# GNN edge message passing followed by shared and routed expert feed-forward layer

A Trainium2 kernel in raw Bass, and a series of changes to it. Each change is traced through the code, then its result is given.

The kernel normalizes node rows, stores them to `xn_d`, and then processes edges in NG groups, with two buffers each for edge attributes (`es`) and gathered source rows (`xs`). For each group DVE forms path products in SUB parts; PE sums them by destination window in PSUM, ACT evicts and re-evicts the sums around a transpose, and PE selects by path coefficient and places the result on node rows in banks BM onward. Extra passes under `nmax > 0` cover groups in which a quarter's destinations span more than one window. A second normalization feeds two shared experts and routed experts, whose rows are gathered, multiplied and scattered by item. Engines are ordered by explicit semaphores: counters such as `part_ok`, `part_used` and `ev_ok` between engines, and per-buffer counts such as `e_in` and `x_in` for DMAs.

## The inputs

The reference program's inputs, by name, type and shape:

~~~text
x: float32 [625, 512]
src: int32 [20000]
dst: int32 [20000]
edge_attr_512: float32 [20000, 512]
L0_gnn_path_coeffs: float32 [64]
L0_gnn_path_indices: int32 [64, 3]
L0_ffn_Wr: float32 [512, 64]
L0_ffn_sWg: float32 [2, 512, 512]
L0_ffn_sWu: float32 [2, 512, 512]
L0_ffn_sWd: float32 [2, 512, 512]
L0_ffn_Wg: float32 [64, 512, 512]
L0_ffn_Wu: float32 [64, 512, 512]
L0_ffn_Wd: float32 [64, 512, 512]
~~~

## The kernel

This version passes the check below. Parts that the changes do not touch are left out, as marked.

~~~python
import concourse.bass as bass
from concourse import mybir
ALU = mybir.AluOpType
ACT = mybir.ActivationFunctionType
AX = mybir.AxisListType
F32 = mybir.dt.float32
I32 = mybir.dt.int32
U32 = mybir.dt.uint32
RMAX = bass.bass_isa.ReduceOp.max
ds = bass.ds
def gnn_moe(nc, x, src, dst, edge_attr, path_coeffs, path_indices, w_router,
            s_gate, s_up, s_down, w_gate, w_up, w_down, out):
    sync, act, pool, pe, dve = nc.sync, nc.scalar, nc.gpsimd, nc.tensor, nc.vector
    N, D = x.shape
    NE_EDGES = src.shape[0]
    NP_PATHS = path_coeffs.shape[0]
    EXT = 32
    NSEG = D // EXT
    E = w_router.shape[1]
    F = w_gate.shape[2]
    TOPK = 6
    EPS = 1e-5
    P = 128
    BP = 125
    NB = N // BP
    KT = D // P
    FT = F // P
    QW = 4
    CW = 4
    EC = QW * CW
    GE = P * EC
    QE = GE // QW
    NG = -(-NE_EDGES // GE)
    NR = NG * QW
    SHORT = NE_EDGES - (NG - 1) * GE
    FQ, REST = divmod(SHORT, QE)
    EC0 = CW * FQ + 1
    WIN = P // QW
    MAXJ = (N - 1) // WIN
    PPQ = P // EXT
    NFT = NP_PATHS // PPQ
    PARTS = 4
    PP = NP_PATHS // PARTS
    HP = PP // 2
    SUB = 2 * PARTS
    FPP = NFT // PARTS
    TA, TC = 64, 32
    TB = TA + TC
    UG = EXT // FPP
    CAP = -(-N // TB) * TB
    MAXB = CAP // TB
    KA = 5
    YR = 8
    OFF = 8192
    LOW, HIGH = -3e38, 3e38
    MAXC = -(-(E + N * TOPK // TB) // 4) * 4
    TCR = MAXC + 4
    assert UG * PP == P and UG * NSEG == P
    NPAIR = N * TOPK
    LPP = -(-(E * CAP + TB) // P)
# ... lines 61 to 63 left out
    def sb(name, shape, dt=F32):
        return nc.alloc_sbuf_tensor(name, shape, dt)
    ident = sb("ident", [P, P])
    X = sb("X", [BP, NB, D])
    WSZ = 2 * KT * F + FT * D
    GSZ = EC * D
    PSZ = EC * HP * EXT
    R_H = 4 * WSZ
    R_HT = R_H + NB * D
    R_HID = R_HT + KT * N
    R_N = R_HID + 2 * FT * BP
    R_PR = 4 * GSZ
    BIG = R_PR + 2 * PSZ
# ... lines 77 to 81 left out
    def weights_in(mem, o):
        gu = mem[:, o:o + 2 * KT * F].rearrange("p (w k f) -> p w k f", w=2, k=KT)
        d = mem[:, o + 2 * KT * F:o + WSZ].rearrange("p (j d) -> p j d", j=FT)
        return gu, d
    def weights(slot):
        return weights_in(ring, slot * WSZ)
# ... lines 88 to 90 left out
    H = hmem[0:BP, :].rearrange("p (b d) -> p b d", b=NB)
# ... lines 92 to 95 left out
    O_EV = 2 * EC * WIN
    O_PL = O_EV + 3 * D
    O_HID = NB * TOPK * E
# ... lines 99 to 108 left out
    def later(parts, size, dt=F32):
        o = at[0]
        at[0] += size
        assert at[0] <= BIG - R_N
        v = nodes[0:parts, o:o + size]
        return v if dt is F32 else v.bitcast(dt)
# ... lines 115 to 122 left out
    def for_lists(parts, size):
        o = at_list[0]
        at_list[0] += size
        assert at_list[0] <= R_N
        return big[0:parts, o:o + size]
# ... lines 128 to 156 left out
    def until_products(parts, size, dt=F32):
        o = at_tmp[0]
        at_tmp[0] += size
        assert at_tmp[0] <= BIG
        v = big[0:parts, o:o + size]
        return v if dt is F32 else v.bitcast(dt)
# ... lines 163 to 210 left out
    ps = nc.alloc_psum_tensor("ps", [P, 8 * 512], F32)
    def bank(k, n=512):
        return ps[:, 512 * k:512 * k + n]
    xn_d = nc.dram_tensor("xn_d", [N, D], F32).ap()
    h_d = nc.dram_tensor("h_d", [N, D], F32).ap()
    pair_d = nc.dram_tensor("pair_d", [P * LPP, 4], I32).ap()
    y_d = nc.dram_tensor("y_d", [(N + P - BP) * YR, D], F32).ap()
    ct_d = nc.dram_tensor("ct_d", [TCR, 4], I32).ap()
    def sem(name):
        return nc.alloc_semaphore(name)
    class Count:
        def __init__(self, eng, name):
            self.eng, self.sem, self.n = eng, sem(name), 0
        def __call__(self, ins):
            self.n += 1
            ins.then_inc(self.sem, 1)
            return self.n
        def own(self):
            self.eng.wait_ge(self.sem, self.n)
    V, A, G, T = Count(dve, "dve_n"), Count(act, "act_n"), Count(pool, "pool_n"), Count(pe, "pe_n")
    def VV(ins):
        V(ins)
        V.own()
    def after(eng, c, n=None):
        eng.wait_ge(c.sem, c.n if n is None else n)
    ticks, pe_ticks = sem("pool_ticks"), sem("pe_ticks")
    def pool_ready():
        pool.sem_inc(ticks, 1)
    def pe_ready():
        pe.sem_inc(pe_ticks, 1)
    def load(eng, name, *pairs, strided=False):
        s = sem(name)
        for o, i in pairs:
            eng.dma_start(o, i, allow_slow_non_contiguous=strided).then_inc(s, 16)
        return s, 16 * len(pairs)
    def rows(pairs_of):
        cut = BP // 16 * 16
        return [pairs_of(slice(0, cut)), pairs_of(slice(cut, BP))]
    e_in = [sem(f"e_in{k}") for k in (0, 1)]
    x_in = [sem(f"x_in{k}") for k in (0, 1)]
    def load_edges(s, first, until=None, quarters=range(QW), short=False):
        for h in quarters:
            if until is not None:
                sync.wait_ge(part_ok, until + 2 * h)
            if short and h == FQ:
                sync.dma_start(es[s][0:REST, CW * FQ, :], edge_attr[FQ * QE:SHORT, :]).then_inc(e_in[s], 16)
            else:
                sync.dma_start(es[s][:, CW * h:CW * (h + 1), :].rearrange("p r d -> p (r d)"),
                               edge_attr[ds(first + QE * h, QE), :].rearrange("(p r) d -> p (r d)", r=CW)
                               ).then_inc(e_in[s], 16)
    PER = 3
    def gather_sources(s, table, c0, until=None, chunks=EC):
        for c in range(chunks):
            if until is not None and c % PER == 0:
                pool.wait_ge(part_ok, until + c // PER)
            pool.indirect_dma_start(xs[s][:, c, :], None, xn_d[:, :],
                                    bass.IndirectOffsetOnAxis(ap=table[:, c0 + c:c0 + c + 1], axis=0)
                                    ).then_inc(x_in[s], 16)
    s_x, n_x = load(sync, "ld_x", *rows(lambda r: (X[r, :, :], x.rearrange("(b p) d -> p b d", p=BP)[r])))
    g_src = G(pool.memset(src_r[0:QW, :], 0))
    G(pool.memset(ident[:, :], 0.0))
    G(pool.memset(ones[:, :], 1.0))
    G.own()
    G(pool.affine_select(out=ident[:, :], in_=ident[:, :], compare_op=ALU.not_equal, fill=1.0,
                         base=0, pattern=[[-1, P]], channel_multiplier=1))
    G(pool.affine_select(out=tri[:, :], in_=ones[:, :], compare_op=ALU.is_gt, fill=0.0,
                         base=0, pattern=[[1, P]], channel_multiplier=-1))
    G(pool.iota(iotaw[:, :], pattern=[[1, N]], base=0, channel_multiplier=0,
                allow_small_or_imprecise_dtypes=True))
    G(pool.iota(woff[:, :], pattern=[[WIN, MAXJ + 1]], base=0, channel_multiplier=0,
                allow_small_or_imprecise_dtypes=True))
    G(pool.iota(steps[:, :], pattern=[[WIN, MAXJ]], base=WIN, channel_multiplier=0,
                allow_small_or_imprecise_dtypes=True))
    G(pool.iota(gtab[:, :], pattern=[[GE, NG]], base=SHORT - GE, channel_multiplier=0))
    G(pool.memset(es[0][:, CW * FQ, :], 0.0))
    G(pool.iota(lane_i[:, :], pattern=[[1, 1]], base=0, channel_multiplier=1))
    G(pool.iota(quart_i[:, :], pattern=[[0, P]], base=0, channel_multiplier=1))
    G(pool.iota(quarter[:, :], pattern=[[1, QW], [0, WIN]], base=0, channel_multiplier=0,
                allow_small_or_imprecise_dtypes=True))
    G(pool.affine_select(out=lo_of[:, :], in_=ones[0:NR, 0:NG], compare_op=ALU.is_ge, fill=0.0,
                         base=0, pattern=[[-QW, NG]], channel_multiplier=1))
    G(pool.iota(ioe[:, :], pattern=[[1, E]], base=0, channel_multiplier=0,
                allow_small_or_imprecise_dtypes=True))
    G(pool.iota(tcol[:, :], pattern=[[1, 1]], base=0, channel_multiplier=1,
                allow_small_or_imprecise_dtypes=True))
    G(pool.iota(segi[:, :], pattern=[[-PP, UG], [0, NSEG]], base=P, channel_multiplier=1))
    G(pool.iota(segm[:, :], pattern=[[0, UG], [1, NSEG]], base=1, channel_multiplier=0,
                allow_small_or_imprecise_dtypes=True))
    pay4 = pay[:, :, :]
    G(pool.iota(pay4[:, :, 0].rearrange("p (b k) -> p b k", b=NB), pattern=[[BP, NB], [0, TOPK]],
# ... lines 301 to 316 left out
    def by_lane(r):
        return r[FQ:QW, :].rearrange("g (p r) -> g p r", r=CW)[:, 0:REST, 0]
# ... lines 319 to 321 left out
    def load_ends(name, r, ends):
        return load(act, name,
                    (r[QW:NR, :], ends[SHORT:NE_EDGES].rearrange("(g e) -> g e", e=QE)),
                    (r[0:FQ, :], ends[0:FQ * QE].rearrange("(g e) -> g e", e=QE)),
                    (by_lane(r), ends[FQ * QE:SHORT].rearrange("(g e) -> g e", g=1)), strided=True)
    s_src, n_src = load_ends("ld_src", src_r, src)
    s_dst, n_dst = load_ends("ld_dst", dst_r, dst)
    s_pi, n_pi = load(act, "ld_paths", (praw[:, :], path_indices.rearrange("(a n) c -> a (n c)", a=1)))
    cview = path_coeffs.rearrange("(t q) -> q t", q=PP)
    iview = path_indices.rearrange("(t q) c -> q t c", q=PP)
    pairs = []
    for qq in range(PARTS):
        pairs.append((cof[:, qq:qq + 1], cview[:, qq:qq + 1].unsqueeze(0).broadcast_to([UG, PP, 1])))
        pairs.append((i3i[:, qq:qq + 1], iview[:, qq, 2:3].unsqueeze(0).broadcast_to([UG, PP, 1])))
    s_co, n_co = load(sync, "ld_coef", *pairs, strided=True)
    s_wr, n_wr = load(act, "ld_router", (wr[:, :, :], w_router.rearrange("(p k) e -> p k e", k=KT)))
    act.wait_ge(G.sem, g_const)
    s_zero, n_zero = load(act, "fill_rows", (y_d[N * YR:, :], es[0][TC:TC + (P - BP) * YR, CW * FQ, :]))
    s_fill, n_fill = load(act, "fill_pairs", (pair_d.rearrange("(p r) c -> p r c", r=LPP), fill[:, :, :]))
    def layer_norm(dst_of, make_block=None):
        for b in range(NB):
            if make_block:
                make_block(b)
            V(dve.bn_stats(bn6[:, b, :], X[:, b, :]))
        V.own()
        for b in range(NB):
            V(dve.bn_aggr(mv[:, b, :], bn6[:, b, :]))
        V.own()
        var, ve, r0, r1, tmp = mv[:, :, 1], st[:, 0, :], st[:, 1, :], st[:, 2, :], st[:, 3, :]
        VV(dve.tensor_scalar(ve, var, EPS, None, ALU.add))
        after(act, V)
        A(act.activation(r0, ve, ACT.Sqrt))
        after(dve, A)
        VV(dve.reciprocal(r1, r0))
        VV(dve.tensor_tensor(tmp, r1, r1, ALU.mult))
        VV(dve.tensor_tensor(tmp, tmp, ve, ALU.mult))
        VV(dve.tensor_scalar(tmp, tmp, -0.5, 1.5, ALU.mult, ALU.add))
        VV(dve.tensor_tensor(r1, r1, tmp, ALU.mult))
        done = []
        for b in range(NB):
            done.append(V(dve.tensor_scalar(dst_of(b), X[:, b, :], mv[:, b, 0:1], r1[:, b:b + 1],
                                            ALU.subtract, ALU.mult)))
        return done
    sync.wait_ge(s_x, n_x)
    sync.wait_ge(G.sem, g_const)
    load_edges(0, 0, quarters=range(2), short=True)
    def store_rows(eng, name, b0, b1):
        return load(eng, name, *rows(lambda r: (xn_d.rearrange("(b p) d -> p b d", p=BP)[r, b0:b1], xn[r, b0:b1])))
    dve.wait_ge(s_x, n_x)
    ln1 = layer_norm(lambda b: xn[:, b, :])
    act.wait_ge(V.sem, ln1[2])
    s_xa, n_xa = store_rows(act, "st_xn_a", 0, 3)
    sync.wait_ge(V.sem, ln1[NB - 1])
    s_xb, n_xb = store_rows(sync, "st_xn_b", 3, NB)
    after(dve, G, g_const)
    dve.wait_ge(s_src, n_src)
    VV(dve.tensor_copy(src_q, src_r))
    v_src = V.n
    after(pe, G, g_const)
    after(pe, V, v_src)
    for r in range(CW):
        ins = pe.transpose(bank(0)[:, NR * r:NR * (r + 1)],
                           src_q.rearrange("g (p r) -> g r p", r=CW)[:, r, :], ident[0:NR, 0:NR])
    t_src = T(ins)
    dve.wait_ge(s_dst, n_dst)
# ... lines 387 to 432 left out
    for qq in range(PARTS):
        V(dve.tensor_scalar(sel[:, qq, :], segm[:, :], i3f[:, qq:qq + 1], cof[:, qq:qq + 1],
                            ALU.is_equal, ALU.mult))
    VV(dve.tensor_scalar(half[:, 0:1], tcol[:, :], float(TA), None, ALU.is_ge))
    VV(dve.tensor_scalar(half[:, 1:2], tcol[:, :], float(TC), None, ALU.is_ge))
    VV(dve.scalar_tensor_tensor(half[:, 1:2], tcol[:, :], float(2 * TC), half[:, 1:2], ALU.is_ge, ALU.add))
    VV(dve.scalar_tensor_tensor(half[:, 1:2], tcol[:, :], float(3 * TC), half[:, 1:2], ALU.is_ge, ALU.add))
    for k, m in ((0, 2.0), (1, 4.0)):
        V(dve.tensor_scalar(halfm[:, k:k + 1], half[:, k:k + 1], YR * OFF * m, None, ALU.add))
    for o in (bank(2), bank(7)):
        V(dve.memset(o, 0.0))
    v_sel = V.n
    def rows_stored(eng):
        eng.wait_ge(s_xa, n_xa)
        eng.wait_ge(s_xb, n_xb)
    rows_stored(sync)
    load_edges(0, 0, quarters=range(2, QW), short=True)
    sync.wait_ge(x_in[0], 16 * EC0)
    sync.wait_ge(s_zero, n_zero)
    load_edges(1, SHORT)
    after(pool, V, v_idx)
    rows_stored(pool)
    gather_sources(0, idx, 0, chunks=EC0)
    gather_sources(1, idx, EC)
    for eng in (sync, act, pool, pe, dve):
        eng.wait_ge(V.sem, v_tab)
    nmax = nc.values_load(ntab[0:1, 0:1], min_val=0, max_val=MAXJ)
    part_ok = sem("part_ok")
    part_used = sem("part_used")
    oh_ab, oh_ok = sem("oh_ab"), sem("oh_ok")
    pl_ab, place_ok = sem("pl_ab"), sem("place_ok")
    ev_ok, tp_ok, evt_ok, sel_ok, sum_ok = (sem(n) for n in ("ev_ok", "tp_ok", "evt_ok", "sel_ok", "sum_ok"))
    put_ok = sem("put_ok")
    more_ok, idxx_ok, added_ok = sem("more_ok"), sem("idxx_ok"), sem("added_ok")
    regs = [[dve.alloc_register(f"off{k}_{m}") for m in range(2 * HP)] for k in (0, 1)]
    BA, BS, BM = 0, 2, 3
    def edge_bank(qq):
        return bank(BA + qq % 2)
    def at(t, *of):
        return isinstance(t, int) and t in of
    def one_hots(t, s, bias, c0=0, c1=EC, chunks=EC):
        if c0 == 0 and not at(t, 0, 1):
            act.wait_ge(part_used, SUB * t - SUB)
        for c in range(c0, min(c1, chunks)):
            ins = act.activation(onehot[s][:, c, :], iotaw[:, 0:WIN], ACT.Abs, bias=bias(c))
        if c1 < chunks:
            return
        ins.then_inc(oh_ab, 1)
        act.wait_ge(oh_ab, t + 1)
        act.activation(onehot[s][:, 0:chunks, :], onehot[s][:, 0:chunks, :], ACT.Relu, scale=-1.0,
                       bias=ones[:, 0:1]).then_inc(oh_ok, 1)
    def place_rows(t, bias):
        if not at(t, 0):
            act.wait_ge(put_ok, NB * t)
        act.activation(place, iotaw[:, :], ACT.Abs, bias=bias).then_inc(pl_ab, 1)
        act.wait_ge(pl_ab, t + 1)
        act.activation(place, place, ACT.Relu, scale=-1.0, bias=ones[:, 0:1]).then_inc(place_ok, 1)
    def products(t, s, edges, sources, chunks=EC):
        for k in range(SUB):
            rg = regs[k % 2]
            dve.load(rg, offs[0:1, 2 * HP * k:2 * HP * (k + 1)])
            if k == 0:
                dve.wait_ge(e_in[s], edges)
                dve.wait_ge(x_in[s], sources)
            if k > 1 or not at(t, 0):
                dve.wait_ge(part_used, SUB * t + k - 1)
            for p in range(HP):
                o1 = dve.snap(rg[2 * p], min_val=0, max_val=D - EXT)
                o2 = dve.snap(rg[2 * p + 1], min_val=0, max_val=D - EXT)
                ins = dve.tensor_tensor(pr[k % 2][:, 0:chunks, EXT * p:EXT * (p + 1)],
                                        xs[s][:, 0:chunks, ds(o1, EXT)], es[s][:, 0:chunks, ds(o2, EXT)], ALU.mult)
                if p == HP - 1:
                    ins.then_inc(part_ok, 1)
                if k <= EC // PER and (p % PER == PER - 1 or p == HP - 1):
                    dve.memset(opening[:, PER * k + p // PER:PER * k + p // PER + 1], 0.0)
    def contract(t, s, k, chunks=EC):
        h0 = HP * EXT * (k % 2)
        pe.wait_ge(part_ok, SUB * t + k + 1)
        if k == 0:
            pe.wait_ge(oh_ok, t + 1)
        if k % 2 == 0 and (k > 2 or not at(t, 0)):
            pe.wait_ge(evt_ok, PARTS * t + k // 2 - 1)
        for r in range(CW):
            for h in range(QW):
                if CW * h + r >= chunks:
                    continue
                ins = pe.matmul(edge_bank(k // 2)[WIN * h:WIN * (h + 1), h0:h0 + HP * EXT],
                                onehot[s][:, CW * h + r, :], pr[k % 2][:, CW * h + r, :], start=r == 0,
                                stop=r == min(CW, chunks - CW * h) - 1)
        ins.then_inc(part_used, 1)
    def evict(t, qq):
        act.wait_ge(part_used, SUB * t + 2 * qq + 2)
        if qq > 0 or not at(t, 0):
            act.wait_ge(tp_ok, PARTS * t + qq)
        act.activation(ev.rearrange("p (u q) -> p u q", q=PP),
                       edge_bank(qq).rearrange("p (q u) -> p u q", q=PP), ACT.Copy).then_inc(ev_ok, 1)
    def turn(t, qq):
        pe.wait_ge(ev_ok, PARTS * t + qq + 1)
        for f in range(FPP):
            ins = pe.transpose(edge_bank(qq)[:, P * f:P * (f + 1)], ev[:, P * f:P * (f + 1)], ident[:, :])
        ins.then_inc(tp_ok, 1)
    def evict_turned(t, qq):
        act.wait_ge(tp_ok, PARTS * t + qq + 1)
        if qq > 0 or not at(t, 0):
            act.wait_ge(sel_ok, PARTS * t + qq)
        act.activation(evT, edge_bank(qq), ACT.Copy).then_inc(evt_ok, 1)
    def select(t, qq):
        pe.wait_ge(evt_ok, PARTS * t + qq + 1)
        if qq == 0 and not at(t, 0):
            pe.wait_ge(sum_ok, t)
        for f in range(FPP):
            ins = pe.matmul(bank(BS)[:, P * f:P * (f + 1)], evT[:, P * f:P * (f + 1)], sel[:, qq, :],
                            start=qq == 0 and f == 0, stop=qq == PARTS - 1 and f == FPP - 1)
        ins.then_inc(sel_ok, 1)
    def evict_sums(t):
        act.wait_ge(sel_ok, PARTS * t + PARTS)
        if not at(t, 0):
            act.wait_ge(put_ok, NB * t)
        act.activation(sums, bank(BS), ACT.Copy).then_inc(sum_ok, 1)
    def put(t, blocks, start=False, stop=False):
        pe.wait_ge(sum_ok, t + 1)
        pe.wait_ge(place_ok, t + 1)
        for b in blocks:
            pe.matmul(bank(BM + b)[0:BP, :], place[:, BP * b:BP * (b + 1)], sums,
                      start=start, stop=stop).then_inc(put_ok, 1)
    def add_block(b):
        xv = X[:, b, :].rearrange("p (i u) -> p i u", u=EXT)
        return dve.tensor_tensor(xv, xv, bank(BM + b)[0:BP, :].rearrange("p (u i) -> p i u", u=EXT), ALU.add)
    after(act, V, v_win)
    after(act, G, g_const)
    one_hots(0, 0, lambda c: wdst[:, c:c + 1], chunks=EC0)
    rows_stored(dve)
    dve.wait_ge(s_fill, n_fill)
    after(dve, V, v_sel)
    after(pe, V, v_sel)
    for t in range(NG):
        s = t % 2
        if 0 < t < NG - 1:
            load_edges(1 - s, SHORT + t * GE, SUB * t)
            gather_sources(1 - s, idx, EC * (t + 1), SUB * t)
        chunks = EC if t else EC0
        products(t, s, 16 * QW * (t // 2 + 1), 16 * EC * (t // 2) + 16 * (EC if s else EC0), chunks)
        for k in range(SUB):
            contract(t, s, k, chunks)
            q = PARTS * t + k // 2 - 1
            if q >= 0 and k % 2 == 0:
                turn(q // PARTS, q % PARTS)
                evict_turned(q // PARTS, q % PARTS)
            if q >= 0 and k % 2 == 1:
                select(q // PARTS, q % PARTS)
            if k % 2 == 1:
                evict(t, k // 2)
            if t > 0 and k == 1:
                evict_sums(t - 1)
            if t > 0 and 2 <= k < 2 + NB:
                put(t - 1, range(k - 2, k - 1), start=t == 1)
            if t + 1 < NG and 2 <= k < 6:
                one_hots(t + 1, 1 - s, lambda c: wdst[:, EC * (t + 1) + c:EC * (t + 1) + c + 1],
                         CW * (k - 2), CW * (k - 1))
            if k == SUB - 1:
                place_rows(t, nrow[:, t:t + 1])
    turn(NG - 1, PARTS - 1)
    evict_turned(NG - 1, PARTS - 1)
    select(NG - 1, PARTS - 1)
    evict_sums(NG - 1)
    put(NG - 1, range(NB), stop=True)
    gu_in = [sem(f"gu_in{k}") for k in range(4)]
    d_in = [sem(f"d_in{k}") for k in range(4)]
    def load_shared(e, gu, d):
        return load(sync, f"ld_shared{e}",
                    (gu[:, 0], s_gate[e].rearrange("(p k) f -> p k f", k=KT)),
                    (gu[:, 1], s_up[e].rearrange("(p k) f -> p k f", k=KT)),
                    (d, s_down[e].rearrange("(j p) d -> p j d", p=P)))
    def load_gate_up(e, k):
        gu, d = weights(k)
        for o, i in ((gu[:, 0], w_gate), (gu[:, 1], w_up)):
            sync.dma_start(o, i[ds(e, 1), :, :].rearrange("a (p k) f -> p (a k) f", k=KT)).then_inc(gu_in[k], 16)
    def load_down(e, k):
        gu, d = weights(k)
        sync.dma_start(d.rearrange("p (h m) d -> p h (m d)", m=2),
                       w_down[ds(e, 1), :, :].rearrange("a (h p m) d -> p (a h) (m d)", p=P, m=2)
                       ).then_inc(d_in[k], 16)
    def load_expert(e, k):
        load_gate_up(e, k)
        load_down(e, k)
    for t in range(2):
        sync.wait_ge(part_ok, SUB * (NG - 1) + 3 * t)
        load_gate_up(t, t)
        sync.wait_ge(part_ok, SUB * (NG - 1) + 3 * t + 2)
        load_down(t, t)
    dve.nop().then_inc(added_ok, 1)
    def more_item(j, g, first, chunks):
        x = j * NG + g
        t = x + NG
        c0 = g * EC
        load_edges(1, first, short=chunks < EC)
        pool.wait_ge(part_ok, SUB * t)
        pool_ready()
        pool.tensor_copy(idxx[:, :], idx[:, ds(c0, EC)]).then_inc(idxx_ok, 1)
        pool.wait_ge(idxx_ok, x + 1)
        pool_ready()
        gather_sources(1, idxx, 0, chunks=chunks)
        dve.wait_ge(added_ok, NB * x + NB + 1)
        dve.tensor_scalar(wdx[:, :], wdst[:, ds(c0, EC)], woff[:, ds(j + 1, 1)], None, ALU.add)
        dve.tensor_scalar(nrx[:, :], nrow[:, ds(g, 1)], woff[:, ds(j + 1, 1)], None, ALU.subtract
                          ).then_inc(more_ok, 1)
        products(t, 1, 16 * QW * (NG // 2 + x + 1),
                 16 * EC * (NG // 2) + 16 * EC0 + j * (16 * EC0 + 16 * EC * (NG - 1)) + 16 * EC * g, chunks)
        act.wait_ge(more_ok, x + 1)
        one_hots(t, 1, lambda c: wdx[:, c:c + 1], chunks=chunks)
        place_rows(t, nrx[:, :])
        for qq in range(PARTS):
            contract(t, 1, 2 * qq, chunks)
            contract(t, 1, 2 * qq + 1, chunks)
            evict(t, qq)
            turn(t, qq)
            evict_turned(t, qq)
            select(t, qq)
        evict_sums(t)
        pe.wait_ge(added_ok, NB * x + NB + 1)
        put(t, range(NB), start=True, stop=True)
        dve.wait_ge(put_ok, NB * t + NB)
        for b in range(NB):
            add_block(b).then_inc(added_ok, 1)
    none_left = sem("none_left")
    with nc.If(nmax > 0):
        dve.wait_ge(put_ok, NB * NG)
        for b in range(NB):
            add_block(b).then_inc(added_ok, 1)
        with nc.Fori(0, nmax) as j:
            sync.wait_ge(part_ok, SUB * (j * NG + NG))
            more_item(j, 0, 0, EC0)
            with nc.Fori(1, NG) as g:
                first = sync.value_load(gtab[0:1, ds(g, 1)], min_val=0, max_val=NE_EDGES - GE)
                sync.wait_ge(part_ok, SUB * (j * NG + g + NG))
                more_item(j, g, first, EC)
        for b in range(NB):
            dve.memset(bank(BM + b), 0.0).then_inc(none_left, 1)
        dve.wait_ge(none_left, NB)
    nparts = nmax * (NG * SUB) + NG * SUB
    y_out = [sem(f"y_out{s}") for s in range(4)]
    pool.wait_ge(s_fill, n_fill)
    for s in range(4):
        for k in (0, 1):
            pool.dma_start(none[s][k:k + 1, :], src[0:4].unsqueeze(0)).then_inc(y_out[s], 16)
    sync.wait_ge(part_used, nparts)
    shw = [load_shared(0, *shared)]
    load_expert(2, 2)
    def add_messages(b):
        dve.wait_ge(put_ok, NB * (NG - 1) + b + 1)
        VV(add_block(b))
    ln2 = layer_norm(lambda b: H[:, b, :], add_messages)
    V(dve.tensor_scalar(lin[:, 0, :], st[:, 2, :], 1.0, None, ALU.add))
# ... lines 686 to 690 left out
    BC, BEU, BT, BEG, BH, BY = 2, 3, 4, 5, 6, 7
    QF = E // 4
# ... lines 693 to 722 left out
    UPS = 8
    v_spread = {}
    UP = [(w, j, k) for w in (0, 1) for j in range(FT) for k in range(KT)]
    def shared_up_part(u, og, ou, n0, n1):
        b = u % NB
        for w, j, k in UP[n0:n1]:
            ins = pe.matmul(bank((og, ou)[w])[:, BP * j:BP * (j + 1)], shared[0][:, w, k, P * j:P * (j + 1)],
                            hT[:, k, BP * b:BP * (b + 1)], start=k == 0, stop=k == KT - 1)
        if n1 == len(UP):
            ins.then_inc(ge_ok, 1)
    def shared_up(u, og, ou, lag=1):
        if u % NB == 0:
            pe.wait_ge(*shw[u // NB])
        if u in v_spread:
            after(pe, V, v_spread[u])
        pe.wait_ge(he_ok, u + lag)
        shared_up_part(u, og, ou, 0, len(UP))
    def shared_hidden(u, og, ou):
        if u == 0:
            act.wait_ge(s_h, n_h)
        act.wait_ge(ge_ok, u + 1)
        act.wait_ge(he_ok, u + 1)
        act.activation(sg_e, bank(og)[:, 0:FT * BP], ACT.Silu).then_inc(se_ok, 1)
        dve.wait_ge(se_ok, u + 1)
        dve.wait_ge(de_ok, u + 1)
        dve.tensor_tensor(hids, sg_e, bank(ou)[:, 0:FT * BP], ALU.mult).then_inc(he_ok, 1)
    def shared_down(u, o, stop=True):
        pe.wait_ge(he_ok, u + 2)
        pe.wait_ge(ye_ok, u + 1 if o == BEG else u)
        for j in range(FT):
            ins = pe.matmul(bank(o)[0:BP, :], hids[:, BP * j:BP * (j + 1)], shared[1][:, j, :],
                            start=j == 0, stop=stop and j == FT - 1)
        ins.then_inc(de_ok, 1)
    def shared_add(u, o):
        b = u % NB
        dve.wait_ge(de_ok, u + 2)
        dve.wait_ge(ye_ok, u + 1)
        if u == 0:
            after(dve, A, a_x)
        dve.tensor_tensor(X[:, b, :], X[:, b, :], bank(o)[0:BP, :], ALU.add).then_inc(ye_ok, 1)
    def keep_clock(n):
        for _ in range(n):
            pe.matmul(bank(BC), weights(0)[0][:, 0, 0, 0:P], weights(0)[0][:, 0, 0, :], start=True, stop=True)
    def route(b):
        after(pe, A, a_ht[b])
        if b > 2:
            after(pe, A, a_lg[b - 3])
        for k in range(KT):
            ins = pe.matmul(lg[b], hT[:, k, BP * b:BP * (b + 1)], wr[:, k, :], start=k == 0, stop=k == KT - 1)
        T(ins)
        after(act, T)
        A(act.activation(lgs[:, b, 0:E], lg[b], ACT.Copy))
        a_lg.append(A.n)
# ... lines 776 to 778 left out
    act.activation(wmax[0:1, 0:1], ones[0:1, 0:1], ACT.Exp)
    pe.wait_ge(s_wr, n_wr)
    pe.wait_ge(gu_in[0], 32)
    keep_clock(4)
# ... lines 783 to 851 left out
    C = 1 + 2 * TOPK
    def mark(e):
        if e >= 2:
            after(dve, T, t_list[e - 2])
        V(dve.tensor_tensor(oneh[e % 2], iotaw[0:BP, 1:1 + TB].unsqueeze(1).broadcast_to([BP, NB, TB]),
                            rkm[:, :, e:e + 1].broadcast_to([BP, NB, TB]), ALU.is_equal))
        v_mark[e] = V.n
    def pick(e, o):
        after(pe, V, v_mark[e])
        for b in range(NB):
            ins = pe.matmul(o, oneh[e % 2][:, b, :], vals[:, b, :], start=b == 0, stop=b == NB - 1)
        t_list[e] = T(ins)
    FILL = (7, 10, 14, 17, 19)
# ... lines 865 to 894 left out
    def sums_of(k):
        if k >= 2:
            dve.wait_ge(en_ok, k - 1)
        VV(dve.tensor_tensor(hot, idxf[:, :, k:k + 1].broadcast_to([BP, NB, E]),
                             ioe[0:BP, :].unsqueeze(1).broadcast_to([BP, NB, E]), ALU.is_equal))
        VV(dve.tensor_tensor(lgs[:, :, 0:E], hot, rk, ALU.mult))
        V(dve.tensor_tensor(entry[k % 2][:, :, 0, :], hot, codes[:, :, k:k + 1].broadcast_to([BP, NB, E]), ALU.mult))
        V(dve.tensor_tensor(entry[k % 2][:, :, 1, :], hot, vals[:, :, 1 + k:2 + k].broadcast_to([BP, NB, E]), ALU.mult))
        VV(dve.tensor_reduce(desf3[:, :, k], lgs[:, :, 0:E], axis=AX.X, op=ALU.add))
        VV(dve.scalar_tensor_tensor(rank6[:, :, k], idxf[:, :, k], -float(CAP), desf3[:, :, k], ALU.mult, ALU.add))
    def ranks(k):
        VV(dve.tensor_tensor(oneh[k % 2], iotaw[0:BP, 0:TB].unsqueeze(1).broadcast_to([BP, NB, TB]),
                             rank6[:, :, k:k + 1].broadcast_to([BP, NB, TB]), ALU.is_equal))
        v_entry[k] = V.n
    def entries(k):
        sums_of(k)
        ranks(k)
    def enter(k):
        after(pe, V, v_entry[k])
        for b in range(NB):
            ins = pe.matmul(table, oneh[k % 2][:, b, :], entry[k % 2][:, b].rearrange("p w e -> p (w e)"),
                            start=k == 0 and b == 0, stop=k == TOPK - 1 and b == NB - 1)
        ins.then_inc(en_ok, 1)
    def take_table():
        dve.wait_ge(en_ok, TOPK)
        V(dve.tensor_copy(two, table.rearrange("p (w e) -> p w e", w=2)))
        VV(dve.tensor_scalar(idx_1[:, KA:E], table[:, KA:E], float(YR * OFF), None, ALU.add))
        VV(dve.tensor_single_scalar(idx_1[:, KA:E], idx_1[:, KA:E], 3, op=ALU.logical_shift_right))
        return V.n
    def early_pairs(e0, e1):
# ... lines 925 to 935 left out
        return V.n
    def spread(ready, e0, e1, of):
        n = e1 - e0
        o = bank(BEU)
# ... lines 940 to 953 left out
    def pairs_out(first, end):
        for m in range(first, end):
            pool.indirect_dma_start(pair_d[:, :], bass.IndirectOffsetOnAxis(ap=desi[:, m:m + 1], axis=0),
                                    pay[:, m, :], None).then_inc(s_pair, 16)
    def has_more(eng, t):
        flag = mrow[0:1, t:t + 1] if isinstance(t, int) else crow[0:1, ds(4 * t + 2, 1)]
        return eng.value_load(flag, min_val=0, max_val=1) > 0
    def gather(s, t, at_):
        def rows_of(n):
            if isinstance(t, int):
                row = idx_1[0:n, t:t + 1]
            else:
                row = gi[s][0:n, 0:1]
            pool.indirect_dma_start(xg[s][0:n], None, h_d[:, :],
                                    bass.IndirectOffsetOnAxis(ap=row, axis=0),
                                    bounds_check=N - 1, oob_is_err=False).then_inc(g_in[s], 16)
# ... lines 970 to 992 left out
        load_down(t, t % 4)
        if t == 38:
            sync.wait_ge(de_ok, NB + 1)
            shw.append(load_shared(1, *shared))
    def transpose_rows(t, s, gathered):
        k2 = s % 2
        pe.wait_ge(g_in[s], gathered)
        pe.wait_ge(xt_ok, t + 2)
        for k in range(KT):
            ins = pe.transpose(bank(BT)[:, TB * k:TB * (k + 1)],
                               xg[s].rearrange("p (q k) -> p k q", k=KT)[:, k, :], ident[0:TB, 0:TB])
        ins.then_inc(tr_ok, 1)
        act.wait_ge(tr_ok, t + 1)
        act.wait_ge(gu_ok, t + 1)
        act.activation(xgT[k2], bank(BT)[:, 0:KT * TB].rearrange("p (k n) -> p k n", k=KT),
                       ACT.Copy).then_inc(xt_ok, 1)
    def scatter(t, s, at_):
        more = has_more(pool, t)
        pool.wait_ge(y_ok, t + 2)
        pool_ready()
        def row_of(k):
            return sia[:, k, t:t + 1] if isinstance(t, int) else si[s][:, k:k + 1]
        def rows_out(k, w):
            pool.indirect_dma_start(y_d.rearrange("r (h d) -> (r h) d", d=w),
                                    bass.IndirectOffsetOnAxis(ap=row_of(k), axis=0),
                                    yb[s][:, k * D // 2:k * D // 2 + w], None,
                                    bounds_check=N * YR * D // w - 1, oob_is_err=False
                                    ).then_inc(y_out[s], 16)
# ... lines 1021 to 1025 left out
    def gate_up_item(t, s, loads):
# ... lines 1027 to 1037 left out
        W = F // 4
# ... lines 1039 to 1046 left out
        W = F // 2
# ... lines 1048 to 1054 left out
        act.wait_ge(hd_ok, t + 1)
        act.activation(sg[k2][:, 0:2 * P], bank(k2)[:, 0:2 * P], ACT.Silu)
        act.activation(sg[k2][:, 2 * P:3 * P], bank(BC)[:, 0:P], ACT.Silu).then_inc(sg_ok, 1)
        dve.wait_ge(sg_ok, t + 1)
        dve.wait_ge(ht_ok, t + 1)
        dve.tensor_tensor(hid[k2][:, 0:2 * P], sg[k2][:, 0:2 * P], bank(k2)[:, 2 * P:4 * P], ALU.mult)
        dve.tensor_tensor(hid[k2][:, 2 * P:3 * P], sg[k2][:, 2 * P:3 * P], bank(BC)[:, P:2 * P],
                          ALU.mult).then_inc(hd_ok, 1)
    def transpose_hidden(t, s):
        k2 = s % 2
        pe.wait_ge(hd_ok, t + 3)
        pe.wait_ge(hc_ok, t + 1)
        pe.transpose(bank(BH)[:, 2 * P:3 * P], hid[k2][:, 2 * P:3 * P], ident[:, :])
        for m in range(2):
            ins = pe.transpose(bank(BH)[:, P * m:P * (m + 1)],
                               hid[k2][:, 0:2 * P].rearrange("p (c m) -> p m c", m=2)[:, m, :], ident[:, :])
        ins.then_inc(ht_ok, 1)
        act.wait_ge(ht_ok, t + 3)
        act.wait_ge(dn_ok, t + 3)
        act.activation(hTs[k2][:, :], bank(BH)[:, 0:3 * P], ACT.Copy).then_inc(hc_ok, 1)
    def down(t, s, at_, used, loaded):
        k2 = s % 2
        gu, d = weights(s)
        more = has_more(pe, t)
        pe.wait_ge(hc_ok, t + 2)
        pe.wait_ge(y_ok, t + 1)
        pe.wait_ge(d_in[s], loaded)
        W = D // 4
# ... lines 1083 to 1089 left out
        W = D // 2
# ... lines 1091 to 1096 left out
        W = D // 4
# ... lines 1098 to 1107 left out
    def first_items(i):
        transpose_rows(4 * i, 0, 16 * i + 16)
        if at(i, 0):
            shared_up_part(0, BEU, 1, FILL[KA - 1], FILL[KA - 1] + 1)
            list_products(KA - 1, KA)
            pool.wait_ge(tr_ok, 1)
            after(pool, V, v_idx[KA - 1])
            gather(0, KA - 1, KA - 1)
# ... lines 1116 to 1130 left out
    def quad(i, left, at_=None, up=None, dn=None):
        for s in range(4):
            t = 4 * i + s
            a = t if at_ is None else at_ + s
            if s + 6 < left and not at(t, 0, 1, 2):
                pool.wait_ge(tr_ok, t + 3)
                gather((s + 2) % 4, t + 6, t + 6)
            if s + 1 < left:
# ... lines 1139 to 1171 left out
            if at(t, 1, 2):
                for n in (5, 6, 7) if at(t, 1) else (8,):
                    pool.wait_ge(tr_ok, n - 3)
                    gather(n % 4, n, n)
            if at(t, 0, KA):
# ... lines 1177 to 1196 left out
    O = Count(dve, "ov_n")
    def OO(ins):
        O(ins)
        O.own()
    with nc.If(nquad > QF):
# ... lines 1202 to 1237 left out
        with nc.Fori(QF, nquad) as i:
            o = 4 * (i - QF)
            sync.wait_ge(y_ok, 4 * i + 1)
            for s in range(4):
# ... lines 1242 to 1244 left out
                sync.wait_ge(g_in[s], 16 * i)
                sync.dma_start(Lg[:, ds(o + s, 1), :], pair_d[ds(row, TB), :].unsqueeze(1)).then_inc(ov_in, 16)
                for h in range(P // TA):
                    sync.dma_start(Ls[TA * h:TA * (h + 1), 0, ds(o + s, 1), :],
                                   pair_d[ds(row, TA), :].unsqueeze(1)).then_inc(ov_in, 16)
                for h in range(P // TC):
                    sync.dma_start(Ls[TC * h:TC * (h + 1), 1, ds(o + s, 1), :],
                                   pair_d[ds(row + TA, TC), :].unsqueeze(1)).then_inc(ov_in, 16)
            n_ov = 64 * (1 + P // TA + P // TC)
            dve.wait_ge(ov_in, n_ov * (i - QF) + n_ov)
            pool.wait_ge(ov_in, n_ov * (i - QF) + n_ov)
            pool.wait_ge(tr_ok, 4 * i)
            for s in range(4):
                gather(s, 4 * i + s, o + s)
# ... lines 1259 to 1267 left out
    def rows_of_block(b):
        return y_d[BP * b * YR:(BP * b + P) * YR, :].rearrange("(p k) d -> p k d", k=YR)
    ov = out.rearrange("(b p) d -> p b d", p=BP)
    tot = ring[0:BP, 3 * WSZ:3 * WSZ + NB * D].rearrange("p (b d) -> p b d", b=NB)
    def read_rows(b, k):
        return load(sync, f"ld_y{b}_{k}", (yall[:, b, k:k + 3], rows_of_block(b)[:, k:k + 3]))
    yl = [[read_rows(b, k) for k in (0, 3)] for b in range(NB)]
    outs = []
    def sum_rows(b):
        for y in yl[b]:
            dve.wait_ge(*y)
        VV(dve.tensor_tensor(yall[0:BP, b, 0:3], yall[0:BP, b, 0:3], yall[0:BP, b, 3:6], ALU.add))
        VV(dve.tensor_tensor(tot[:, b, :], yall[0:BP, b, 0], yall[0:BP, b, 1], ALU.add))
        VV(dve.tensor_tensor(tot[:, b, :], tot[:, b, :], yall[0:BP, b, 2], ALU.add))
    def sum_three(b):
        dve.wait_ge(*yl[b][1])
        VV(dve.tensor_tensor(tot[:, b, :], yall[0:BP, b, 3], yall[0:BP, b, 4], ALU.add))
        VV(dve.tensor_tensor(tot[:, b, :], tot[:, b, :], yall[0:BP, b, 5], ALU.add))
        VV(dve.tensor_tensor(X[:, b, :], X[:, b, :], tot[:, b, :], ALU.add))
    three_ok = sem("three_ok")
    def three_rows(b, o):
        pe.wait_ge(*yl[b][0])
        for k in range(3):
            ins = pe.matmul(bank(o)[0:BP, :], ident[0:BP, 0:BP], yall[0:BP, b, k], start=False, stop=k == 2)
        ins.then_inc(three_ok, 1)
    def store(b):
        after(sync, V)
        outs.append(load(sync, f"st_out{b}", *rows(lambda r: (ov[r, b], X[r, b, :]))))
    def finish(b):
        dve.wait_ge(ye_ok, NB + 2 + b)
        VV(dve.tensor_tensor(X[:, b, :], X[:, b, :], tot[:, b, :], ALU.add))
        store(b)
    def add_down(b, o):
        dve.wait_ge(three_ok, b - (NB - 3))
        VV(dve.tensor_tensor(X[:, b, :], X[:, b, :], bank(o)[0:BP, :], ALU.add))
        store(b)
# ... lines 1304 to 1323 left out
_INS = ["x", "src", "dst", "edge_attr_512", "L0_gnn_path_coeffs", "L0_gnn_path_indices", "L0_ffn_Wr",
        "L0_ffn_sWg", "L0_ffn_sWu", "L0_ffn_sWd", "L0_ffn_Wg", "L0_ffn_Wu", "L0_ffn_Wd"]
def kernel(**inputs):
# ... lines 1327 to 1332 left out
    for name in _INS:
        a = _np.ascontiguousarray(inputs[name])
        arrays[f"in_{name}"] = a
        args.append(nc.dram_tensor(f"in_{name}", a.shape, _mybir.dt.from_np(a.dtype), kind="ExternalInput").ap())
    args.append(nc.dram_tensor("out_0", inputs["x"].shape, F32, kind="ExternalOutput").ap())
# ... lines 1338 to 1341 left out
~~~

## The check

Each version is built for the chip and then run in the instruction-level simulator with its race detector on. The run must end, and the outputs must be finite and agree with the reference within bounds. A version can fail by a data race (a PSUM bank conflict among them), a semaphore race, a deadlock, NaN or inf, wrong values, a read of memory that it has not written, or a refusal by the build. The simulator fills memory that was never written with NaN and refuses most reads of bytes that still belong to an earlier tile.

## Change 1, to the kernel above

~~~diff
--- before.py
+++ after.py
@@ -465,9 +465,7 @@
     put_ok = sem("put_ok")
     more_ok, idxx_ok, added_ok = sem("more_ok"), sem("idxx_ok"), sem("added_ok")
     regs = [[dve.alloc_register(f"off{k}_{m}") for m in range(2 * HP)] for k in (0, 1)]
-    BA, BS, BM = 0, 2, 3
-    def edge_bank(qq):
-        return bank(BA + qq % 2)
+    BA, BT_, BS, BM = 0, 1, 2, 3
     def at(t, *of):
         return isinstance(t, int) and t in of
     def one_hots(t, s, bias, c0=0, c1=EC, chunks=EC):
@@ -510,32 +508,36 @@
         pe.wait_ge(part_ok, SUB * t + k + 1)
         if k == 0:
             pe.wait_ge(oh_ok, t + 1)
-        if k % 2 == 0 and (k > 2 or not at(t, 0)):
-            pe.wait_ge(evt_ok, PARTS * t + k // 2 - 1)
+        if k > 1 or not at(t, 0):
+            pe.wait_ge(ev_ok, SUB * t + k - 1)
         for r in range(CW):
             for h in range(QW):
                 if CW * h + r >= chunks:
                     continue
-                ins = pe.matmul(edge_bank(k // 2)[WIN * h:WIN * (h + 1), h0:h0 + HP * EXT],
-                                onehot[s][:, CW * h + r, :], pr[k % 2][:, CW * h + r, :], start=r == 0,
+                ins = pe.matmul(bank(BA)[WIN * h:WIN * (h + 1), h0:h0 + HP * EXT], onehot[s][:, CW * h + r, :],
+                                pr[k % 2][:, CW * h + r, :], start=r == 0,
                                 stop=r == min(CW, chunks - CW * h) - 1)
         ins.then_inc(part_used, 1)
-    def evict(t, qq):
-        act.wait_ge(part_used, SUB * t + 2 * qq + 2)
+    def evict(t, k):
+        h0 = HP * EXT * (k % 2)
+        act.wait_ge(part_used, SUB * t + k + 1)
+        if k > 1 or not at(t, 0):
+            act.wait_ge(tp_ok, PARTS * t + k // 2)
+        act.activation(ev.rearrange("p (u q) -> p u q", q=PP)[:, :, HP * (k % 2):HP * (k % 2 + 1)],
+                       bank(BA)[:, h0:h0 + HP * EXT].rearrange("p (q u) -> p u q", q=HP),
+                       ACT.Copy).then_inc(ev_ok, 1)
+    def turn(t, qq):
+        pe.wait_ge(ev_ok, SUB * t + 2 * qq + 2)
         if qq > 0 or not at(t, 0):
-            act.wait_ge(tp_ok, PARTS * t + qq)
-        act.activation(ev.rearrange("p (u q) -> p u q", q=PP),
-                       edge_bank(qq).rearrange("p (q u) -> p u q", q=PP), ACT.Copy).then_inc(ev_ok, 1)
-    def turn(t, qq):
-        pe.wait_ge(ev_ok, PARTS * t + qq + 1)
+            pe.wait_ge(evt_ok, PARTS * t + qq)
         for f in range(FPP):
-            ins = pe.transpose(edge_bank(qq)[:, P * f:P * (f + 1)], ev[:, P * f:P * (f + 1)], ident[:, :])
+            ins = pe.transpose(bank(BT_)[:, P * f:P * (f + 1)], ev[:, P * f:P * (f + 1)], ident[:, :])
         ins.then_inc(tp_ok, 1)
     def evict_turned(t, qq):
         act.wait_ge(tp_ok, PARTS * t + qq + 1)
         if qq > 0 or not at(t, 0):
             act.wait_ge(sel_ok, PARTS * t + qq)
-        act.activation(evT, edge_bank(qq), ACT.Copy).then_inc(evt_ok, 1)
+        act.activation(evT, bank(BT_), ACT.Copy).then_inc(evt_ok, 1)
     def select(t, qq):
         pe.wait_ge(evt_ok, PARTS * t + qq + 1)
         if qq == 0 and not at(t, 0):
@@ -580,8 +582,7 @@
                 evict_turned(q // PARTS, q % PARTS)
             if q >= 0 and k % 2 == 1:
                 select(q // PARTS, q % PARTS)
-            if k % 2 == 1:
-                evict(t, k // 2)
+            evict(t, k)
             if t > 0 and k == 1:
                 evict_sums(t - 1)
             if t > 0 and 2 <= k < 2 + NB:
@@ -632,7 +633,6 @@
         pool.wait_ge(idxx_ok, x + 1)
         pool_ready()
         gather_sources(1, idxx, 0, chunks=chunks)
-        dve.wait_ge(added_ok, NB * x + NB + 1)
         dve.tensor_scalar(wdx[:, :], wdst[:, ds(c0, EC)], woff[:, ds(j + 1, 1)], None, ALU.add)
         dve.tensor_scalar(nrx[:, :], nrow[:, ds(g, 1)], woff[:, ds(j + 1, 1)], None, ALU.subtract
                           ).then_inc(more_ok, 1)
@@ -644,7 +644,8 @@
         for qq in range(PARTS):
             contract(t, 1, 2 * qq, chunks)
             contract(t, 1, 2 * qq + 1, chunks)
-            evict(t, qq)
+            evict(t, 2 * qq)
+            evict(t, 2 * qq + 1)
             turn(t, qq)
             evict_turned(t, qq)
             select(t, qq)
@@ -654,11 +655,13 @@
         dve.wait_ge(put_ok, NB * t + NB)
         for b in range(NB):
             add_block(b).then_inc(added_ok, 1)
+        dve.wait_ge(added_ok, NB * x + 2 * NB + 1)
     none_left = sem("none_left")
     with nc.If(nmax > 0):
         dve.wait_ge(put_ok, NB * NG)
         for b in range(NB):
             add_block(b).then_inc(added_ok, 1)
+        dve.wait_ge(added_ok, NB + 1)
         with nc.Fori(0, nmax) as j:
             sync.wait_ge(part_ok, SUB * (j * NG + NG))
             more_item(j, 0, 0, EC0)
~~~

The change keeps all edge sums in bank(BA), evicts them half by half after each contract, turns them into bank(BT_), and moves the waits on added_ok. Two things are to be checked: whether contract's writes to one half of bank(BA) keep clear of evict's reads of the other half, and whether the moved added_ok waits order every add_block before the next access to its X block.

`bank(BA)` is `ps[:, 0:512]`, one 2 KiB fp32 bank. `contract(0, s, 0)` fills its lower half in all four windows `WIN * h` and raises `part_used` to 1. `evict(0, 0)` waits for that count, and ACT then reads the lower half on all 128 partitions. PE's next work is `contract(0, s, 1)`, which writes the upper half. At t = 0 and k = 1 the guard `if k > 1 or not at(t, 0):` skips the `ev_ok` wait, so PE waits only for `part_ok` at 2, which DVE supplies. For later k the count `SUB * t + k - 1` covers evictions through k − 2 and never k − 1.

The PSUM page of the Trainium skill forbids two engines in one bank and quadrant at once, reads included and at disjoint columns too. The read and the write are therefore an unordered collision.

`added_ok` starts at 1, stands at NB + 1 before the loop, and item x ends by waiting for `NB * x + 2 * NB + 1`, its exact total. That place holds; the first trip already races.

Verdict: it fails with a data race.

Result: the version failed with a data race.

~~~text
PsumBankConflict: PSUM bank conflict (core 0): PE WRITE(ps) and the earlier Activation READ(ps) both use PSUM bank 0, partitions 0-31, and nothing orders them: the earlier instruction is Activation instruction #28 and engine PE is only synchronized with Activation instructions through #27. Two engines may not access one 2048-byte PSUM bank within the same 32-partition quadrant at the same time, reads included and whether or not their bytes overlap (here partitions 0-127 on Activation and 0-31 on PE): the bank is one single-ported RAM per partition and the hardware does not arbitrate. On trn2 the NEFF runs to completion and NRT reports TRAINIUM_NC_ERROR_TYPE_PSUM_COLLISION (NRT_EXEC_COMPLETED_WITH_ERR, code 1004), a colliding read can return corrupted data and a colliding Activation or DVE write is mostly dropped; measured for every pairing of a PE write, an Activation read or write and a DVE read or write in one block, clean across quadrants and across banks. Order the two with a semaphore wait, or put them on different banks. (neuron-cc's scheduler fences such pairs, in a pass concourse does not run; Tile serializes the accesses to each PSUM bank.)
[cut]
~~~

## Change 2, to the kernel above

This one passes the check and is taken as given; later changes start from it.

~~~diff
--- before.py
+++ after.py
@@ -218,6 +218,8 @@
     ct_d = nc.dram_tensor("ct_d", [TCR, 4], I32).ap()
     def sem(name):
         return nc.alloc_semaphore(name)
+    def at(t, *of):
+        return isinstance(t, int) and t in of
     class Count:
         def __init__(self, eng, name):
             self.eng, self.sem, self.n = eng, sem(name), 0
@@ -248,6 +250,8 @@
         return [pairs_of(slice(0, cut)), pairs_of(slice(cut, BP))]
     e_in = [sem(f"e_in{k}") for k in (0, 1)]
     x_in = [sem(f"x_in{k}") for k in (0, 1)]
+    part_ok = sem("part_ok")
+    part_used = sem("part_used")
     def load_edges(s, first, until=None, quarters=range(QW), short=False):
         for h in quarters:
             if until is not None:
@@ -261,12 +265,16 @@
     PER = 3
     def gather_sources(s, table, c0, until=None, chunks=EC):
         for c in range(chunks):
-            if until is not None and c % PER == 0:
-                pool.wait_ge(part_ok, until + c // PER)
+            if until is not None and c % PER == 0 and (c > 0 or not at(until, 0)):
+                pool.wait_ge(part_used, until + c // PER)
             pool.indirect_dma_start(xs[s][:, c, :], None, xn_d[:, :],
                                     bass.IndirectOffsetOnAxis(ap=table[:, c0 + c:c0 + c + 1], axis=0)
                                     ).then_inc(x_in[s], 16)
-    s_x, n_x = load(sync, "ld_x", *rows(lambda r: (X[r, :, :], x.rearrange("(b p) d -> p b d", p=BP)[r])))
+    BA_ = 3
+    def load_x(name, b0, b1):
+        return load(sync, name, *rows(lambda r: (X[r, b0:b1, :], x.rearrange("(b p) d -> p b d", p=BP)[r, b0:b1])))
+    x_first, x_last = load_x("ld_x_a", 0, BA_), load_x("ld_x_b", BA_, NB)
+    load_edges(0, 0, quarters=range(1))
     g_src = G(pool.memset(src_r[0:QW, :], 0))
     G(pool.memset(ident[:, :], 0.0))
     G(pool.memset(ones[:, :], 1.0))
@@ -283,6 +291,7 @@
                 allow_small_or_imprecise_dtypes=True))
     G(pool.iota(gtab[:, :], pattern=[[GE, NG]], base=SHORT - GE, channel_multiplier=0))
     G(pool.memset(es[0][:, CW * FQ, :], 0.0))
+    g_rest = G.n
     G(pool.iota(lane_i[:, :], pattern=[[1, 1]], base=0, channel_multiplier=1))
     G(pool.iota(quart_i[:, :], pattern=[[0, P]], base=0, channel_multiplier=1))
     G(pool.iota(quarter[:, :], pattern=[[1, QW], [0, WIN]], base=0, channel_multiplier=0,
@@ -334,14 +343,11 @@
         pairs.append((cof[:, qq:qq + 1], cview[:, qq:qq + 1].unsqueeze(0).broadcast_to([UG, PP, 1])))
         pairs.append((i3i[:, qq:qq + 1], iview[:, qq, 2:3].unsqueeze(0).broadcast_to([UG, PP, 1])))
     s_co, n_co = load(sync, "ld_coef", *pairs, strided=True)
-    s_wr, n_wr = load(act, "ld_router", (wr[:, :, :], w_router.rearrange("(p k) e -> p k e", k=KT)))
-    act.wait_ge(G.sem, g_const)
-    s_zero, n_zero = load(act, "fill_rows", (y_d[N * YR:, :], es[0][TC:TC + (P - BP) * YR, CW * FQ, :]))
-    s_fill, n_fill = load(act, "fill_pairs", (pair_d.rearrange("(p r) c -> p r c", r=LPP), fill[:, :, :]))
-    def layer_norm(dst_of, make_block=None):
+    act.wait_ge(G.sem, 3)
+    act.activation(wmax[0:1, 0:1], ones[0:1, 0:1], ACT.Sqrt)
+    def layer_norm(dst_of, make_block):
         for b in range(NB):
-            if make_block:
-                make_block(b)
+            make_block(b)
             V(dve.bn_stats(bn6[:, b, :], X[:, b, :]))
         V.own()
         for b in range(NB):
@@ -362,17 +368,23 @@
             done.append(V(dve.tensor_scalar(dst_of(b), X[:, b, :], mv[:, b, 0:1], r1[:, b:b + 1],
                                             ALU.subtract, ALU.mult)))
         return done
-    sync.wait_ge(s_x, n_x)
-    sync.wait_ge(G.sem, g_const)
-    load_edges(0, 0, quarters=range(2), short=True)
     def store_rows(eng, name, b0, b1):
         return load(eng, name, *rows(lambda r: (xn_d.rearrange("(b p) d -> p b d", p=BP)[r, b0:b1], xn[r, b0:b1])))
-    dve.wait_ge(s_x, n_x)
-    ln1 = layer_norm(lambda b: xn[:, b, :])
-    act.wait_ge(V.sem, ln1[2])
-    s_xa, n_xa = store_rows(act, "st_xn_a", 0, 3)
+    def x_there(b):
+        if b in (0, BA_):
+            dve.wait_ge(*(x_last if b else x_first))
+    ln1 = layer_norm(lambda b: xn[:, b, :], x_there)
+    act.wait_ge(V.sem, ln1[BA_ - 1])
+    s_xa, n_xa = store_rows(act, "st_xn_a", 0, BA_)
     sync.wait_ge(V.sem, ln1[NB - 1])
-    s_xb, n_xb = store_rows(sync, "st_xn_b", 3, NB)
+    s_xb, n_xb = store_rows(sync, "st_xn_b", BA_, NB)
+    sync.wait_ge(G.sem, g_rest)
+    load_edges(0, 0, quarters=range(1, QW), short=True)
+    act.wait_ge(s_xa, n_xa)
+    s_wr, n_wr = load(act, "ld_router", (wr[:, :, :], w_router.rearrange("(p k) e -> p k e", k=KT)))
+    act.wait_ge(G.sem, g_const)
+    s_zero, n_zero = load(act, "fill_rows", (y_d[N * YR:, :], es[0][TC:TC + (P - BP) * YR, CW * FQ, :]))
+    s_fill, n_fill = load(act, "fill_pairs", (pair_d.rearrange("(p r) c -> p r c", r=LPP), fill[:, :, :]))
     after(dve, G, g_const)
     dve.wait_ge(s_src, n_src)
     VV(dve.tensor_copy(src_q, src_r))
@@ -445,20 +457,15 @@
     def rows_stored(eng):
         eng.wait_ge(s_xa, n_xa)
         eng.wait_ge(s_xb, n_xb)
-    rows_stored(sync)
-    load_edges(0, 0, quarters=range(2, QW), short=True)
     sync.wait_ge(x_in[0], 16 * EC0)
     sync.wait_ge(s_zero, n_zero)
     load_edges(1, SHORT)
     after(pool, V, v_idx)
     rows_stored(pool)
     gather_sources(0, idx, 0, chunks=EC0)
-    gather_sources(1, idx, EC)
     for eng in (sync, act, pool, pe, dve):
         eng.wait_ge(V.sem, v_tab)
     nmax = nc.values_load(ntab[0:1, 0:1], min_val=0, max_val=MAXJ)
-    part_ok = sem("part_ok")
-    part_used = sem("part_used")
     oh_ab, oh_ok = sem("oh_ab"), sem("oh_ok")
     pl_ab, place_ok = sem("pl_ab"), sem("place_ok")
     ev_ok, tp_ok, evt_ok, sel_ok, sum_ok = (sem(n) for n in ("ev_ok", "tp_ok", "evt_ok", "sel_ok", "sum_ok"))
@@ -468,8 +475,6 @@
     BA, BS, BM = 0, 2, 3
     def edge_bank(qq):
         return bank(BA + qq % 2)
-    def at(t, *of):
-        return isinstance(t, int) and t in of
     def one_hots(t, s, bias, c0=0, c1=EC, chunks=EC):
         if c0 == 0 and not at(t, 0, 1):
             act.wait_ge(part_used, SUB * t - SUB)
@@ -569,6 +574,7 @@
         s = t % 2
         if 0 < t < NG - 1:
             load_edges(1 - s, SHORT + t * GE, SUB * t)
+        if t < NG - 1:
             gather_sources(1 - s, idx, EC * (t + 1), SUB * t)
         chunks = EC if t else EC0
         products(t, s, 16 * QW * (t // 2 + 1), 16 * EC * (t // 2) + 16 * (EC if s else EC0), chunks)
~~~

## Change 3, on top of change 2

~~~diff
--- before.py
+++ after.py
@@ -251,7 +251,6 @@
     e_in = [sem(f"e_in{k}") for k in (0, 1)]
     x_in = [sem(f"x_in{k}") for k in (0, 1)]
     part_ok = sem("part_ok")
-    part_used = sem("part_used")
     def load_edges(s, first, until=None, quarters=range(QW), short=False):
         for h in quarters:
             if until is not None:
@@ -266,7 +265,7 @@
     def gather_sources(s, table, c0, until=None, chunks=EC):
         for c in range(chunks):
             if until is not None and c % PER == 0 and (c > 0 or not at(until, 0)):
-                pool.wait_ge(part_used, until + c // PER)
+                pool.wait_ge(part_ok, until + c // PER)
             pool.indirect_dma_start(xs[s][:, c, :], None, xn_d[:, :],
                                     bass.IndirectOffsetOnAxis(ap=table[:, c0 + c:c0 + c + 1], axis=0)
                                     ).then_inc(x_in[s], 16)
@@ -463,9 +462,11 @@
     after(pool, V, v_idx)
     rows_stored(pool)
     gather_sources(0, idx, 0, chunks=EC0)
+    gather_sources(1, idx, EC)
     for eng in (sync, act, pool, pe, dve):
         eng.wait_ge(V.sem, v_tab)
     nmax = nc.values_load(ntab[0:1, 0:1], min_val=0, max_val=MAXJ)
+    part_used = sem("part_used")
     oh_ab, oh_ok = sem("oh_ab"), sem("oh_ok")
     pl_ab, place_ok = sem("pl_ab"), sem("place_ok")
     ev_ok, tp_ok, evt_ok, sel_ok, sum_ok = (sem(n) for n in ("ev_ok", "tp_ok", "evt_ok", "sel_ok", "sum_ok"))
~~~

The change paces gather_sources by part_ok in place of part_used, allocates part_used later, and issues gather_sources(1, idx, EC) ahead of the loop. Two things are to be checked: whether the part_ok waits hold each gather until products has finished reading xs[1 - s], and whether x_in[1] reaches the count products waits for only when no gather into xs[1] is still in flight.

At trip t the gather targets `xs[1 - s]`, last read by `products(t - 1)`. Its SUB = 8 parts each raise `part_ok` on their last product, reaching 8t in all, and the DVE queue is strict FIFO. For t ≥ 1 chunk c follows a wait for `until + c // PER`, so even chunk 0 follows the last read. At t = 0 no products call has read `xs[1]`. The read side holds.

Ahead of the loop, `gather_sources(1, idx, EC)` issues 16 gathers into `xs[1]`, worth 256 on `x_in[1]`. At t = 0 the loop calls `gather_sources(1 - s, idx, EC * (t + 1), SUB * t)`: the same buffer, the same `idx` columns, 256 more. Chunk 0 fails `(c > 0 or not at(until, 0))` and waits for nothing; between the passes Pool waits on `V.sem`, not on `x_in[1]`.

The DMA page of the Trainium skill says that one queue does not order two DMAs' writes, so `xs[1][:, 0, :]` has two unordered writers. Both carry equal rows, but `products` at t = 1 waits for 256 of 512 increments, which can mix both passes while a chunk has not landed.

Verdict: it fails with a data race.

Result: the version failed with a data race.

~~~text
RaceCondition: Single-core race (core 0)
WRITE(big) without proper synchronization with prior op WRITE(big) that updates x_in1 to 16, but this WRITE only waited on x_in1 >= 0. Both are SDMA packets (numbered per (queue, engine) ring, over the whole run, in the order their producers registered them): prior is packets on SWDGE queue 0 (qPoolDynamic) engines 0,1,2,3,4,5,6,7,8,9,10,11,12,13,14,15 (#13 on engine 0); current is packets on SWDGE queue 0 (qPoolDynamic) engines 0,1,2,3,4,5,6,7,8,9,10,11,12,13,14,15 (#29 on engine 0): same ring (engine 0), but no packet from #13 up to (not including) #29 carries DMB or WB, and a bit on the lat [cut]
[cut]
~~~

## Change 4, on top of change 2

~~~diff
--- before.py
+++ after.py
@@ -457,12 +457,15 @@
     def rows_stored(eng):
         eng.wait_ge(s_xa, n_xa)
         eng.wait_ge(s_xb, n_xb)
+    rows_stored(sync)
+    load_edges(0, 0, quarters=range(2, QW), short=True)
     sync.wait_ge(x_in[0], 16 * EC0)
     sync.wait_ge(s_zero, n_zero)
     load_edges(1, SHORT)
     after(pool, V, v_idx)
     rows_stored(pool)
     gather_sources(0, idx, 0, chunks=EC0)
+    gather_sources(1, idx, EC)
     for eng in (sync, act, pool, pe, dve):
         eng.wait_ge(V.sem, v_tab)
     nmax = nc.values_load(ntab[0:1, 0:1], min_val=0, max_val=MAXJ)
@@ -1002,12 +1005,23 @@
             shw.append(load_shared(1, *shared))
     def transpose_rows(t, s, gathered):
         k2 = s % 2
+        if not at(t, *range(KA)):
+            more = has_more(pe, t)
         pe.wait_ge(g_in[s], gathered)
         pe.wait_ge(xt_ok, t + 2)
-        for k in range(KT):
-            ins = pe.transpose(bank(BT)[:, TB * k:TB * (k + 1)],
-                               xg[s].rearrange("p (q k) -> p k q", k=KT)[:, k, :], ident[0:TB, 0:TB])
-        ins.then_inc(tr_ok, 1)
+        def turned(n):
+            for k in range(KT):
+                ins = pe.transpose(bank(BT)[:, TB * k:TB * k + n],
+                                   xg[s].rearrange("p (q k) -> p k q", k=KT)[0:n, k, :], ident[0:n, 0:n])
+            ins.then_inc(tr_ok, 1)
+        if at(t, *range(KA)):
+            turned(TB)
+        else:
+            pe_ready()
+            with pe.If(more):
+                turned(TB)
+            with pe.Else():
+                turned(TA)
         act.wait_ge(tr_ok, t + 1)
         act.wait_ge(gu_ok, t + 1)
         act.activation(xgT[k2], bank(BT)[:, 0:KT * TB].rearrange("p (k n) -> p k n", k=KT),
@@ -1068,9 +1082,19 @@
                           ALU.mult).then_inc(hd_ok, 1)
     def transpose_hidden(t, s):
         k2 = s % 2
+        if not at(t, *range(KA)):
+            more = has_more(pe, t)
         pe.wait_ge(hd_ok, t + 3)
+        if not at(t, *range(KA)):
+            pe_ready()
         pe.wait_ge(hc_ok, t + 1)
-        pe.transpose(bank(BH)[:, 2 * P:3 * P], hid[k2][:, 2 * P:3 * P], ident[:, :])
+        def further():
+            pe.transpose(bank(BH)[:, 2 * P:3 * P], hid[k2][:, 2 * P:3 * P], ident[:, :])
+        if at(t, *range(KA)):
+            further()
+        else:
+            with pe.If(more):
+                further()
         for m in range(2):
             ins = pe.transpose(bank(BH)[:, P * m:P * (m + 1)],
                                hid[k2][:, 0:2 * P].rearrange("p (c m) -> p m c", m=2)[:, m, :], ident[:, :])
~~~

The change issues loads of es[0] quarters 2 and 3 and a gather into xs[1] before the loop, and makes part of transpose_rows and transpose_hidden conditional on has_more. Two things are to be checked: whether e_in[0] and x_in[1] reach the counts products waits for only when no transfer into those buffers is outstanding, and whether columns left unwritten in bank(BT) and bank(BH) affect no output.

In the version it starts from, `es[0]` receives quarter 0 from the early call and quarters 1 to 3 from `load_edges(0, 0, quarters=range(1, QW), short=True)`: four transfers, 64 on `e_in[0]`, which is what `products` waits for at t = 0. The added `load_edges(0, 0, quarters=range(2, QW), short=True)` writes quarters 2 and 3 again. Between the calls the printed lines make SP wait only in `rows_stored(sync)`, for the `xn` stores, and not for `e_in[0]` at 48.

The DMA page of the Trainium skill gives no write order to two DMAs on one queue, so quarter 2 has two unordered writers. The values agree, but `e_in[0]` now counts to 96, and 64 no longer means that all four quarters have landed.

`gather_sources(1, idx, EC)` likewise repeats the t = 0 gather into `xs[1]`. Pool reaches that repeat only after `EC0 + EC` gathers and the `v_tab` wait, whereas SP reloads directly after the stores, so `es[0]` is met first. The columns that `turned(TA)` leaves in `bank(BT)`, and the conditional part of `bank(BH)`, belong to expert items after the edge loop and do not affect this race.

Verdict: it fails with a data race.

Result: the version failed with a data race.

~~~text
RaceCondition: Single-core race (core 0)
WRITE(big) without proper synchronization with prior op WRITE(big) that updates e_in0 to 48, but this WRITE only waited on e_in0 >= 16. Both are SDMA packets (numbered per (queue, engine) ring, over the whole run, in the order their producers registered them): prior is packets on HWDGE queue of SP (qSPDynamicHW) engines 0,1,2,3,4,5,6,7,8,9,10,11,12,13,14,15 (#16 on engine 0); current is packets on HWDGE queue of SP (qSPDynamicHW) engines 0,1,2,3,4,5,6,7,8,9,10,11,12,13,14,15 (#18 on engine 0): same ring (engine 0), but no packet from #16 up to (not including) #18 carries DMB or WB, and a bit o [cut]
[cut]
~~~
